# A change to a kernel

A Trainium2 kernel in Tile for eight cores. Each change is traced through the code before it is run; then its result is given, and at the end why.

## The inputs

From the reference program:

~~~python
kernel_name = 'mk_sandwich_d1_jaxref_r8_2447eb'
~~~

The reference program's inputs, by name, type and shape, before any split over the cores:

~~~text
L0_attn_x: bfloat16 [4, 512, 256]
L0_attn_w_qkv: bfloat16 [768, 256]
L0_attn_b_qkv: bfloat16 [768]
L0_attn_w_out: bfloat16 [256, 256]
L0_attn_b_out: bfloat16 [256]
L0_ffn_W1: bfloat16 [1024, 256]
L0_ffn_W2: bfloat16 [256, 1024]
L0_ffn_W3: bfloat16 [1024, 256]
~~~

## The kernel

This version passes the check below.

~~~python
from contextlib import ExitStack
import numpy as np
import ml_dtypes
import concourse.bass as bass
import concourse.tile as tile
from concourse import mybir
from concourse.replica_groups import (
    PhysicalAddress,
    get_dma_mask_from_physical,
    logical_to_physical_core_id,
)
BF = mybir.dt.bfloat16
F32 = mybir.dt.float32
ACT = mybir.ActivationFunctionType
ALU = mybir.AluOpType
NP_BF = ml_dtypes.bfloat16
EPS = 1e-5
def input_shard_spec():
    return {
        "L0_attn_x": (("core_a", "core_b"), None, None),
        "L0_ffn_W1": (("core_a", "core_b", "hbm"), None),
        "L0_ffn_W2": (("core_a", "core_b", "hbm"), None),
        "L0_ffn_W3": (("core_a", "core_b", "hbm"), None),
    }
C_ID, C_R, C_H, C_ONE, C_I32 = 0, 128, 256, 384, 448
N_CA = 448 + 8 * 256
B_MASK, B_SEL, B_CS = 0, 128, 192
N_CB = 192 + 1024
def _had(n):
    had = np.array([[1.0]])
    while had.shape[0] < n:
        had = np.block([[had, had], [had, -had]])
    return had
def _const_a():
    a = np.zeros((128, N_CA), np.float32)
    a[:, C_ID:C_ID + 128] = np.eye(128)
    for i in range(64):
        a[2 * i + 1, C_R + 2 * i] = -1.0
        a[2 * i, C_R + 2 * i + 1] = 1.0
    a[:, C_H:C_H + 128] = _had(128) / 32.0
    a[:, C_ONE:C_ONE + 16] = 1.0
    a[:, C_ONE + 48:C_ONE + 64] = 1.0
    h8 = _had(8)
    for s in range(8):
        for o in range(8):
            a[:32, C_I32 + s * 256 + o * 32:C_I32 + s * 256 + (o + 1) * 32] = h8[o, s] * np.eye(32)
    return a.astype(NP_BF)
def _rope(pos):
    freqs = 10000.0 ** (-np.arange(8, dtype=np.float64) / 8)
    th = freqs[(np.arange(128) % 16) // 2][:, None] * pos[None, :]
    return np.cos(th), np.sin(th)
def _const_cs():
    c, s = _rope(np.arange(512.0))
    return np.concatenate([c, s], axis=1).astype(NP_BF)
def _const_b():
    out = np.zeros((2, 128, N_CB), np.float32)
    for p in range(2):
        c, s_ = _rope(2.0 * np.arange(256) + p)
        odd = (np.arange(128) // 16) % 2
        for T in range(2):
            for v in range(2):
                for s, tab in enumerate((c, s_)):
                    o = B_CS + T * 512 + v * 256 + s * 128
                    out[p, :, o:o + 128] = tab[:, T * 128:(T + 1) * 128] * (odd == v)[:, None]
        m = np.arange(128)[:, None] <= 2 * np.arange(64)[None, :] + p
        out[p, :, B_MASK:B_MASK + 64] = m
        out[p, :, B_MASK + 64:B_MASK + 128] = m
        for i in range(64):
            out[p, 2 * i + p, B_SEL + i] = 1.0
    return out.astype(NP_BF)
def kernel(tc, ins, outs):
    nc = tc.nc
    x, wqkv, bqkv = ins["L0_attn_x"], ins["L0_attn_w_qkv"], ins["L0_attn_b_qkv"]
    wout, bout = ins["L0_attn_w_out"], ins["L0_attn_b_out"]
    w1, w2, w3 = ins["L0_ffn_W1"], ins["L0_ffn_W2"], ins["L0_ffn_W3"]
    out = outs[0]
    ca_d = nc.inline_tensor(_const_a(), name="const_a")
    cs_d = nc.inline_tensor(_const_cs(), name="const_cs")
    cb_d = nc.inline_tensor(_const_b(), name="const_b")
    GROUPS = [list(range(8))]
    E = mybir.EngineType
    ALL = {E.PE, E.Activation, E.DVE, E.Pool, E.SP}
    with ExitStack() as st:
        sb = st.enter_context(tc.sbuf_pool(name="sb", bufs=1))
        wk = st.enter_context(tc.sbuf_pool(name="wk", bufs=2))
        ps = st.enter_context(tc.psum_pool(name="ps", bufs=1))
        manual = ExitStack()
        manual.enter_context(tc.manual_schedule(engines=ALL))
        def psS(dt=F32, shape=(128, 2, 512)):
            return ps.tile(list(shape), dt, name="psS", tag="S", bufs=2)
        def psP(dt=F32, shape=(128, 512)):
            return ps.tile(list(shape), dt, name="psP", tag="P", bufs=2)
        def psC(dt=F32, shape=(128, 512)):
            return ps.tile(list(shape), dt, name="psC", tag="C", bufs=2)
        xk = sb.tile([128, 4, 256], BF, name="xk")
        xs = x[0, :, :].rearrange("(t p) d -> p t d", p=128)
        ca = sb.tile([128, C_I32], BF, name="ca")
        ca8 = sb.tile([32, 2048], BF, name="ca8")
        cb = sb.tile([128, N_CB], BF, name="cb")
        cs = sb.tile([128, 2, 512], BF, name="cs")
        brow = sb.tile([128, 512], BF, name="brow")
        bqk = sb.tile([128, 512], BF, name="bqk")
        bcol = sb.tile([128, 2], BF, name="bcol")
        w13 = sb.tile([128, 2, 256], BF, name="w13")
        w2c = sb.tile([32, 1024], BF, name="w2c")
        wo = sb.tile([128, 2, 256], BF, name="wo")
        borow = sb.tile([1, 256], BF, name="borow")
        xr = sb.tile([128, 2, 256], BF, name="xr")
        csv = cs_d[:, :].rearrange("p (s t) -> p s t", s=2)
        wqv = wqkv[:, :].rearrange("(two g f) d -> f g two d", f=128, g=2)
        wq = sb.tile([128, 2, 2, 256], BF, name="wq")
        wv = sb.tile([128, 2, 256], BF, name="wv")
        nc.gpsimd.memset(brow[:], 0.0)
        nc.gpsimd.memset(bqk[:], 0.0)
        nc.sync.dma_start(out=xk[:, 0:2, :], in_=xs[:, 0:2, :])
        nc.scalar.dma_start(out=ca[:, 0:256], in_=ca_d[:, 0:256])
        nc.scalar.dma_start(out=wq[:, 0, :, :], in_=wqv[:, 0, 0:2, :])
        nc.scalar.dma_start(out=wq[:, 1, :, :], in_=wqv[:, 1, 0:2, :])
        nc.scalar.preload_act_table_set("natural_log_exp_and_others")
        pid = nc.sync.partition_id()
        par = pid % 2
        cbp = cb_d[bass.ds(par, 1), :, :].rearrange("o p c -> (o p) c")
        nc.sync.dma_start(out=cb[:, 0:B_CS + 512], in_=cbp[:, 0:B_CS + 512])
        nc.sync.dma_start(out=brow[0:1, :], in_=bqkv[0:512].rearrange("(o f) -> o f", o=1))
        nc.sync.dma_start(out=cs[:, :, 0:256], in_=csv[:, :, 0:256])
        nc.sync.dma_start(out=xk[:, 2:4, :], in_=xs[:, 2:4, :])
        nc.sync.dma_start(out=w13[:, 0, :], in_=w1[:, :])
        nc.sync.dma_start(out=w13[:, 1, :], in_=w3[:, :])
        nc.sync.dma_start(out=w2c[:], in_=w2[:, :])
        nc.sync.dma_start(out=ca8[:], in_=ca_d[0:32, C_I32:])
        nc.sync.dma_start(out=wv[:], in_=wqkv[512:768, :].rearrange("(r f) d -> f r d", f=128))
        nc.sync.dma_start(out=ca[:, 256:C_I32], in_=ca_d[:, 256:C_I32])
        nc.sync.dma_start(out=cs[:, :, 256:512], in_=csv[:, :, 256:512])
        nc.sync.dma_start(out=cb[:, B_CS + 512:], in_=cbp[:, B_CS + 512:])
        nc.sync.dma_start(out=wo[:], in_=wout[:, :].rearrange("(r f) d -> f r d", f=128))
        nc.sync.dma_start(out=borow[:], in_=bout[:].rearrange("(o f) -> o f", o=1))
        with nc.allow_non_contiguous_dma(reason="small bias columns"):
            nc.sync.dma_start(out=bcol[:], in_=bqkv[512:768].rearrange("(r f) -> f r", f=128))
        nc.sync.dma_start(
            out=xr[:],
            in_=x[0, :, :].rearrange("(T q two) d -> q T two d", T=2, q=128, two=2)[:, :, bass.ds(par, 1), :].rearrange("q T o d -> q T (o d)"),
        )
        ident = ca[:, C_ID:C_ID + 128]
        warm = sb.tile([128, 512], BF, name="warm")
        nc.vector.memset(warm[:], 0.0)
        onerow = sb.tile([128, 256], BF, name="onerow")
        nc.vector.memset(onerow[:], 1.0)
        eps_t = sb.tile([128, 1], F32, name="eps_t")
        nc.vector.memset(eps_t[:], EPS)
        vp = sb.tile([128, 4, 16, 32], BF, name="vp")
        nc.gpsimd.memset(vp[:], 0.0)
        mhalf = sb.tile([128, 2], F32, name="mhalf")
        nc.gpsimd.memset(mhalf[:], -0.5)
        def warm_pe(n, p=None):
            p = psP() if p is None else p
            for _ in range(n):
                nc.tensor.matmul(p[:], warm[:, 0:128], warm[:], start=True, stop=True)
        def warm_s(n, cnt):
            for i in range(cnt):
                nc.tensor.matmul(pS[n][:, i % 2, 448:512], warm[:, 0:128], warm[:, 0:64], start=True, stop=True)
        def ln_rstd(mv, n, name):
            rs = wk.tile([128, n], F32, name="rs_" + name)
            nc.gpsimd.tensor_scalar(rs[:], mv[:, :, 1], EPS, None, ALU.add)
            nc.gpsimd.tensor_tensor(rs[:], rs[:], mhalf[:, 0:n], ALU.pow)
            return rs
        def ln_bn(src_list, name):
            n = len(src_list)
            stt = wk.tile([128, n, 6], F32, name="bst_" + name)
            mv = wk.tile([128, n, 2], F32, name="mv_" + name)
            for i, s in enumerate(src_list):
                nc.vector.bn_stats(stt[:, i, :], s)
            for i in range(n):
                nc.vector.bn_aggr(mv[:, i, :], stt[:, i, :])
            return mv
        def ln_rstd_act(mv, n, name):
            lnv = wk.tile([128, n], F32, name="lnv_" + name)
            nc.scalar.activation(lnv[:], mv[:, :, 1], ACT.Ln, bias=eps_t[:])
            rs = wk.tile([128, n], F32, name="rs_" + name)
            nc.scalar.activation(rs[:], lnv[:], ACT.Exp, scale=-0.5)
            return rs
        wT = sb.tile([128, 2, 2, 2, 256], BF, name="wT")
        def prep_wqk_mm(g):
            pw = psS(F32, (128, 2, 2, 256))
            for k in range(2):
                for w in range(2):
                    nc.tensor.matmul(pw[:, k, w, :], wq[:, g, w, k * 128:(k + 1) * 128], ca[:, C_ID:C_ID + 256], start=True, stop=True)
            return pw
        wvT = sb.tile([128, 2, 256], BF, name="wvT")
        def prep_wv():
            p = psC(BF, (128, 2, 256))
            for k in range(2):
                for r in range(2):
                    nc.tensor.transpose(p[:, k, r * 128:(r + 1) * 128], wv[:, r, k * 128:(k + 1) * 128], ident)
            return p
        def prep_bias():
            pr = lambda ap, o: ap.rearrange("p (f two) -> p f two", two=2)[:, :, o]
            nc.gpsimd.tensor_scalar(pr(bqk[0:1, :], 0), pr(brow[0:1, :], 1), -1.0, None, ALU.mult)
            nc.gpsimd.tensor_copy(pr(bqk[0:1, :], 1), pr(brow[0:1, :], 0))
        def brw(s, r):
            return (brow, bqk)[s][:, r * 128:(r + 1) * 128]
        xT = sb.tile([128, 2, 4, 192], BF, name="xT")
        idsel = cb[:, B_SEL:B_SEL + 64]
        def front_xh(T, mv, rs):
            xh = wk.tile([128, 2, 256], BF, name="xh", tag="xh")
            for i in range(2):
                nc.vector.tensor_scalar(xh[:, i, :], xk[:, 2 * T + i, :], mv[:, i, 0:1], rs[:, i:i + 1], ALU.subtract, ALU.mult)
            return xh
        def front_xT_mm(xh, i, p):
            for k in range(2):
                nc.tensor.matmul(p[:, k, 0:128], xh[:, i, k * 128:(k + 1) * 128], ident, start=True, stop=True)
                nc.tensor.matmul(p[:, k, 128:192], xh[:, i, k * 128:(k + 1) * 128], idsel, start=True, stop=True)
            return p
        kT = sb.tile([128, 2, 512], BF, name="kT")
        qT = sb.tile([128, 2, 2, 256], BF, name="qT")
        csO = [cb[:, B_CS + T * 512:B_CS + (T + 1) * 512].rearrange("p (v s t) -> p v s t", v=2, s=2) for T in range(2)]
        def q_mm(T, g, p):
            for s in range(2):
                nc.tensor.matmul(p[:, s, :], brw(s, g), onerow[:, 0:128], start=True, stop=False)
                for k in range(2):
                    nc.tensor.matmul(p[:, s, :], wT[:, g, k, 0, s * 128:(s + 1) * 128], xT[:, k, 2 * T:2 * T + 2, 128:192], start=False, stop=(k == 1))
            return p
        def q_rope1(T, g, p):
            tq = wk.tile([128, 2, 2, 128], BF, name="tq", tag="tq")
            nc.vector.tensor_tensor(tq[:], p[:].unsqueeze(1).to_broadcast([128, 2, 2, 128]), csO[T], ALU.mult)
            return tq
        def q_rope2(T, g, tq, eng):
            eng.tensor_tensor(qT[:, g, :, T * 128:(T + 1) * 128], tq[:, :, 0, :], tq[:, :, 1, :], ALU.add)
        def k_mm(T, g, p):
            for s in range(2):
                nc.tensor.matmul(p[:, s, :], brw(s, 2 + g), onerow[:], start=True, stop=False)
                for k in range(2):
                    nc.tensor.matmul(p[:, s, :], wT[:, g, k, 1, s * 128:(s + 1) * 128], xT[:, k, 2 * T:2 * T + 2, 0:128], start=False, stop=(k == 1))
            return p
        def k_rope1(T, g, p):
            tk = wk.tile([128, 2, 256], BF, name="tk", tag="tk")
            nc.vector.tensor_tensor(tk[:], p[:], cs[:, :, T * 256:(T + 1) * 256], ALU.mult)
            return tk
        def k_rope2(T, g, tk, eng):
            eng.tensor_tensor(kT[:, g, T * 256:(T + 1) * 256], tk[:, 0, :], tk[:, 1, :], ALU.add)
        def v_mm(T, p):
            for i in range(2):
                for k in range(2):
                    nc.tensor.matmul(p[:, i, :], xT[:, k, 2 * T + i, 0:128], wvT[:, k, :], start=(k == 0), stop=(k == 1))
            return p
        def v_copy(T, p):
            for v in range(2):
                nc.scalar.copy(
                    vp[:, 2 * T:2 * T + 2, :, :].rearrange("p t (h v) c -> p t h v c", v=2)[:, :, :, v, 16 * v:16 * v + 16],
                    p[:].rearrange("p t (h v c) -> p t h v c", v=2, c=16)[:, :, :, v, :],
                )
        mask2 = cb[:, B_MASK:B_MASK + 128]
        aT = sb.tile([128, 2, 256], BF, name="aT")
        onesv = [ca[:, C_ONE:C_ONE + 32], ca[:, C_ONE + 32:C_ONE + 64]]
        BLK = (
            ((1, 64, 64, 0), (0, 0, 128, 64)),
            ((0, 128, 128, 0), (1, 128, 128, 128), (3, 192, 64, 256), (2, 128, 128, 320)),
        )
        PVO = ((0, 1), (0, 1, 2, 3))
        def scores(T, g, v, pS, ip, base):
            for kt, q0, n, off in BLK[T]:
                for ii in range(2):
                    i = 2 * ip + ii
                    sl = slice(32 * i, 32 * i + 32)
                    nc.tensor.matmul(pS[:, ii, base + off:base + off + n], kT[sl, g, kt * 128:(kt + 1) * 128], qT[sl, g, v, q0:q0 + n], start=True, stop=True, tile_position=(32 * i, 0))
        def pv(T, g, v, po, pl, ips, pts, base, first, last):
            blks = {b[0]: b for b in BLK[T]}
            for kt in PVO[T]:
                _, q0, n, off = blks[kt]
                qs = slice(q0 - 128 * T, q0 - 128 * T + n)
                for w in range(2):
                    for ip, p in zip(ips, pts):
                        for ii in range(2):
                            i = 2 * ip + ii
                            sl = slice(32 * i, 32 * i + 32)
                            h = g * 8 + 2 * i + v
                            f, l = first and kt == PVO[T][0], last and kt == PVO[T][-1]
                            lhs = (vp[:, kt, h, :], onesv[v])[w]
                            nc.tensor.matmul((po, pl)[w][sl, qs], lhs, p[:, ii, base + off:base + off + n], start=f, stop=l, tile_position=(0, 32 * i))
        def normalize(T, g):
            po, pl = acc[T, g]
            rl = wk.tile([128, 128], F32, name="rl", tag="rl")
            nc.vector.reciprocal(rl[:], pl[:])
            nc.vector.tensor_tensor(aT[:, g, T * 128:(T + 1) * 128], po[:], rl[:], ALU.mult)
        STEPS = [(0, g, None, ip) for g in range(2) for ip in range(2)] + [(1, g, v, ip) for g in range(2) for v in range(2) for ip in range(2)]
        pS, pt, acc = {}, {}, {}
        def s_mm(n):
            T, g, v, ip = STEPS[n]
            pS[n] = psS()
            if T == 0:
                for v in range(2):
                    scores(0, g, v, pS[n], ip, 192 * v)
            else:
                scores(1, g, v, pS[n], ip, 0)
        def s_exp(n):
            T, g, v, ip = STEPS[n]
            w = 384 if T == 0 else 448
            p = pt[n] = wk.tile([128, 2, w], BF, name=f"pt{T}", tag=f"pt{T}", bufs=4)
            nc.scalar.activation(p[:], pS[n][:, :, 0:w], ACT.Exp, scale=0.25)
        def s_mask(n, eng):
            T, g, v, ip = STEPS[n]
            p = pt[n]
            if T == 0:
                m = p[:].rearrange("p i (v c) -> p (i v) c", v=2)[:, :, 0:128]
                eng.tensor_tensor(m, m, mask2.unsqueeze(1).to_broadcast([128, 4, 128]), ALU.mult)
            else:
                eng.tensor_tensor(p[:, :, 256:384], p[:, :, 256:384], mask2.unsqueeze(1).to_broadcast([128, 2, 128]), ALU.mult)
        def s_pv2(n):
            T, g, v, ip = STEPS[n]
            if (T, g) not in acc:
                acc[T, g] = (psP(F32, (128, 128)), psP(F32, (128, 128)))
            po, pl = acc[T, g]
            two = [pt[n - 1], pt[n]]
            if T == 0:
                for v in range(2):
                    pv(0, g, v, po, pl, [0, 1], two, 192 * v, v == 0, v == 1)
            else:
                pv(1, g, v, po, pl, [0, 1], two, 0, v == 0, v == 1)
        mine = sb.tile([128, 768], BF, name="mine")
        every = sb.tile([128, 8, 768], BF, name="every")
        def prep_w13():
            p = psS(BF, (128, 2, 1024))[:, 0, 0:512]
            for k in range(2):
                for w in range(2):
                    c = k * 256 + w * 128
                    nc.tensor.transpose(p[:, c:c + 128], w13[:, w, k * 128:(k + 1) * 128], ident)
            return p
        def prep_w2():
            pu = psS()[:, 0, 0:256]
            for s in range(8):
                nc.tensor.matmul(pu, w2c[:, s * 128:(s + 1) * 128], ca8[:, s * 256:(s + 1) * 256], start=(s == 0), stop=(s == 7))
            return pu
        def prep_w2b(u2):
            pu2 = psC(F32, (128, 256))
            nc.tensor.matmul(pu2[:], ca[:, C_H:C_H + 128], u2[:], start=True, stop=True)
            return pu2
        share = {}
        def share_start():
            share["st"] = ExitStack()
            cc = share["cc"] = share["st"].enter_context(tc.collective(replica_groups=GROUPS, shared_outs=[every[:]], sems=1))
            share["inc"] = cc.remote_dma_broadcast_einops(every[:], mine[:], remote_sem=cc.sems[0], repeat="R p f -> S p R f")
        def share_wait():
            cc = share["cc"]
            cc.wait_inc(cc.sems[0], share["inc"], acquire=[every[:]])
            share["st"].close()
        woT = sb.tile([128, 2, 256], BF, name="woT")
        brow2 = sb.tile([1, 256], BF, name="brow2")
        def prep_wo():
            p = psC(BF, (128, 2, 256))
            for k in range(2):
                for r in range(2):
                    nc.tensor.transpose(p[:, k, r * 128:(r + 1) * 128], wo[:, r, k * 128:(k + 1) * 128], ident)
            nc.vector.tensor_copy(woT[:], p[:])
        def prep_bo():
            pb = psC(F32, (1, 256))
            for k in range(2):
                nc.tensor.matmul(pb[:], bcol[:, k:k + 1], woT[:, k, :], start=(k == 0), stop=(k == 1))
            nc.vector.tensor_tensor(brow2[:], pb[:], borow[:], ALU.add)
        x1 = sb.tile([128, 2, 256], BF, name="x1")
        fin = sb.tile([128, 2, 256], BF, name="fin")
        def chain(T):
            def ln_rstd1(mv, name):
                return ln_rstd(mv, 1, name) if name != "l41" else ln_rstd_act(mv, 1, name)
            py = psC(F32, (128, 256)) if T == 0 else psP(F32, (128, 256))
            nc.tensor.matmul(py[:], onerow[0:1, 0:128], brow2[:], start=True, stop=False)
            for k in range(2):
                nc.tensor.matmul(py[:], aT[:, k, T * 128:(T + 1) * 128], woT[:, k, :], start=False, stop=(k == 1))
            mv = ln_bn([py[:]], f"l2{T}")
            rs = ln_rstd1(mv, f"l2{T}")
            yield
            t1 = wk.tile([128, 256], BF, name="t1", tag="t1")
            nc.vector.tensor_scalar(t1[:], py[:], mv[:, 0, 0:1], rs[:], ALU.subtract, ALU.mult)
            nc.vector.tensor_tensor(x1[:, T, :], t1[:], xr[:, T, :], ALU.add)
            mv = ln_bn([x1[:, T, :]], f"l3{T}")
            rs = ln_rstd1(mv, f"l3{T}")
            yield
            z = wk.tile([128, 256], BF, name="z", tag="z")
            nc.vector.tensor_scalar(z[:], x1[:, T, :], mv[:, 0, 0:1], rs[:], ALU.subtract, ALU.mult)
            pz = psC(BF, (128, 2, 128))
            for k in range(2):
                nc.tensor.transpose(pz[:, k, :], z[:, k * 128:(k + 1) * 128], ident)
            zT = wk.tile([128, 2, 128], BF, name="zT", tag="zT")
            nc.vector.tensor_copy(zT[:], pz[:])
            yield
            hid = wk.tile([128, 8, 128], BF, name="hid", tag="hid")
            for jp in range(4):
                pg = psC(F32, (128, 2, 2, 128)) if T == 0 else psS(F32, (128, 2, 2, 256))[:, :, :, 0:128]
                for w in range(2):
                    for jj in range(2):
                        for k in range(2):
                            c = k * 256 + w * 128
                            nc.tensor.matmul(pg[:, w, jj, :], every[:, 2 * jp + jj, c:c + 128], zT[:, k, :], start=(k == 0), stop=(k == 1))
                hj = hid[:, 2 * jp:2 * jp + 2, :]
                sg = wk.tile([128, 2, 128], BF, name="sg", tag="sg")
                nc.scalar.activation(sg[:], pg[:, 0, :, :], ACT.Silu)
                nc.vector.tensor_tensor(hj, pg[:, 1, :, :], sg[:], ALU.mult)
                yield
            if T == 1:
                nc.scalar.preload_act_table_set("natural_log_exp_and_others")
            pd = psC(F32, (128, 256)) if T == 0 else psP(F32, (128, 256))
            for j in range(8):
                nc.tensor.matmul(pd[:], hid[:, j, :], every[:, :, 512 + j * 32:512 + (j + 1) * 32], start=(j == 0), stop=(j == 7))
            mv = ln_bn([pd[:]], f"l4{T}")
            rs = ln_rstd1(mv, f"l4{T}")
            yield
            t2 = wk.tile([128, 256], BF, name="t2", tag="t2")
            nc.vector.tensor_scalar(t2[:], pd[:], mv[:, 0, 0:1], rs[:], ALU.subtract, ALU.mult)
            nc.vector.tensor_tensor(fin[:, T, :], t2[:], x1[:, T, :], ALU.add)
            yield
        V = nc.vector
        G = nc.gpsimd
        warm_pe(6)
        mv0 = ln_bn([xk[:, 0, :], xk[:, 1, :]], "l10")
        rs0 = ln_rstd_act(mv0, 2, "l10")
        pw0 = prep_wqk_mm(0)
        nc.scalar.copy(wT[:, 0, 0, :, :], pw0[:, 0, :, :])
        nc.scalar.copy(wT[:, 0, 1, :, :], pw0[:, 1, :, :])
        prep_bias()
        xh0 = front_xh(0, mv0, rs0)
        px0 = front_xT_mm(xh0, 0, psP(F32, (128, 2, 192)))
        px1 = front_xT_mm(xh0, 1, psP(F32, (128, 2, 192)))
        V.tensor_copy(xT[:, :, 0, :], px0[:])
        nc.scalar.copy(xT[:, :, 1, :], px1[:])
        pw1 = prep_wqk_mm(1)
        nc.scalar.copy(wT[:, 1, 0, :, :], pw1[:, 0, :, :])
        nc.scalar.copy(wT[:, 1, 1, :, :], pw1[:, 1, :, :])
        nc.scalar.preload_act_table_set("exp_and_others")
        mv1 = ln_bn([xk[:, 2, :], xk[:, 3, :]], "l11")
        rs1 = ln_rstd(mv1, 2, "l11")
        pk = k_mm(0, 0, psP(F32, (128, 2, 256)))
        pq = q_mm(0, 0, psC(F32, (128, 2, 128)))
        pk1 = k_mm(0, 1, psP(F32, (128, 2, 256)))
        pq1 = q_mm(0, 1, psC(F32, (128, 2, 128)))
        tk = k_rope1(0, 0, pk)
        tq = q_rope1(0, 0, pq)
        k_rope2(0, 0, tk, V)
        q_rope2(0, 0, tq, V)
        p13 = prep_w13()
        nc.scalar.copy(mine[:, 0:512], p13)
        pu = prep_w2()
        u2 = wk.tile([128, 256], BF, name="u2", tag="u2", bufs=1)
        nc.scalar.copy(u2[:], pu)
        s_mm(0)
        warm_s(0, 6)
        s_mm(1)
        warm_s(1, 6)
        tk1 = k_rope1(0, 1, pk1)
        tq1 = q_rope1(0, 1, pq1)
        k_rope2(0, 1, tk1, V)
        q_rope2(0, 1, tq1, V)
        pwv = prep_wv()
        s_exp(0)
        nc.scalar.copy(wvT[:], pwv[:])
        pu2 = prep_w2b(u2)
        s_mask(0, V)
        xh1 = front_xh(1, mv1, rs1)
        s_exp(1)
        nc.scalar.copy(mine[:, 512:768], pu2[:])
        share_start()
        s_mm(2)
        pv0 = v_mm(0, psC(F32, (128, 2, 256)))
        v_copy(0, pv0)
        s_mask(1, V)
        px2 = front_xT_mm(xh1, 0, psC(F32, (128, 2, 192)))
        s_exp(2)
        s_mm(3)
        nc.scalar.copy(xT[:, :, 2, :], px2[:])
        px3 = front_xT_mm(xh1, 1, psC(F32, (128, 2, 192)))
        V.tensor_copy(xT[:, :, 3, :], px3[:])
        s_pv2(1)
        s_exp(3)
        pk = k_mm(1, 0, psC(F32, (128, 2, 256)))
        pq = q_mm(1, 0, psC(F32, (128, 2, 128)))
        s_mask(2, V)
        tk = k_rope1(1, 0, pk)
        tq = q_rope1(1, 0, pq)
        k_rope2(1, 0, tk, V)
        q_rope2(1, 0, tq, V)
        s_mm(4)
        s_mask(3, V)
        s_mm(5)
        warm_s(5, 8)
        normalize(0, 0)
        pk1 = k_mm(1, 1, psC(F32, (128, 2, 256)))
        pq1 = q_mm(1, 1, psC(F32, (128, 2, 128)))
        s_pv2(3)
        s_exp(4)
        s_mask(4, G)
        tk1 = k_rope1(1, 1, pk1)
        tq1 = q_rope1(1, 1, pq1)
        pv1 = v_mm(1, psC(F32, (128, 2, 256)))
        v_copy(1, pv1)
        k_rope2(1, 1, tk1, V)
        q_rope2(1, 1, tq1, V)
        s_mm(6)
        s_exp(5)
        s_mask(5, G)
        normalize(0, 1)
        prep_wo()
        s_mm(7)
        s_exp(6)
        s_pv2(5)
        prep_bo()
        s_mm(8)
        c0 = chain(0)
        s_mask(6, V)
        s_exp(7)
        next(c0)
        s_mask(7, V)
        s_mm(9)
        s_pv2(7)
        s_exp(8)
        s_mask(8, V)
        s_mm(10)
        normalize(1, 0)
        s_exp(9)
        s_mask(9, V)
        s_mm(11)
        s_pv2(9)
        next(c0)
        s_exp(10)
        s_mask(10, V)
        s_exp(11)
        nc.scalar.preload_act_table_set("silu_and_others")
        share_wait()
        s_mask(11, V)
        s_pv2(11)
        warm_pe(2, psC())
        next(c0)
        normalize(1, 1)
        warm_pe(2, psC())
        next(c0)
        c1 = chain(1)
        next(c1)
        next(c0)
        next(c0)
        next(c1)
        next(c0)
        next(c0)
        warm_pe(3)
        next(c1)
        next(c1)
        next(c1)
        next(c0)
        for _ in c1:
            pass
        manual.close()
        fin_all = sb.tile([128, 4, 2, 2, 256], BF, name="fin_all")
        with tc.collective(replica_groups=GROUPS, shared_outs=[fin_all[:]], sems=1) as cc:
            for arm in tc.SwitchCoreId([mybir.EngineType.Pool, mybir.EngineType.SP, mybir.EngineType.Activation]):
                rank = arm.logical % 8
                node = arm.pa.node_id
                if rank == 0:
                    total = 0
                    dst = logical_to_physical_core_id(arm.logical, node)
                    for r in range(1, 8):
                        src = logical_to_physical_core_id(arm.logical + r, node)
                        total += 2 * bin(get_dma_mask_from_physical(src, dst)).count("1")
                    cc.wait_entry_barrier(synchronizes=[fin_all[:]])
                    ov = out[:, :, :].rearrange("b (T q two) d -> q (b T) two d", T=2, q=128, two=2)
                    nc.sync.dma_start(out=ov[:, 0:2, 0, :], in_=fin[:])
                    cc.wait_inc(cc.sems[0], total, acquire=[fin_all[:]])
                    fv = fin_all[:].rearrange("q b T p d -> q (b T) p d")
                    nc.scalar.dma_start(out=ov[:, 2:5, :, :], in_=fv[:, 2:5, :, :])
                    nc.sync.dma_start(out=ov[:, 0:2, 1, :], in_=fv[:, 0:2, 1, :])
                    nc.sync.dma_start(out=ov[:, 5:8, :, :], in_=fv[:, 5:8, :, :])
                else:
                    dst = logical_to_physical_core_id(arm.logical - rank, node)
                    pa = PhysicalAddress.from_phys(dst, node_id=node)
                    for T in range(2):
                        cc.remote_dma(
                            fin_all[:, rank // 2, T, rank % 2, :],
                            fin[:, T, :],
                            remote_sem=cc.sems[0],
                            pid=pa.pnc,
                            routing_id=pa.rid,
                            dma_engine_mask=get_dma_mask_from_physical(arm.pa.phys, dst),
                        )
~~~

## The check

Each version is built for the chip and then run in the instruction-level simulator with its race detector on. The run must end, and the outputs must be finite and agree with the reference within bounds. A version can fail by a data race, a semaphore race, a deadlock, NaN or inf, wrong values, a read of memory that it has not written, or a refusal by the build. The simulator fills memory that was never written with NaN and refuses most reads of bytes that still belong to an earlier tile. Tile gives a tile its slot at its first write; tiles of one tag take their slots in the order in which the code first writes them, while other ready work may be reordered; a deadlock over slots is found when the kernel is built.

## Change 1, to the kernel above

~~~diff
--- before.py
+++ after.py
@@ -88,10 +88,8 @@
         manual.enter_context(tc.manual_schedule(engines=ALL))
         def psS(dt=F32, shape=(128, 2, 512)):
             return ps.tile(list(shape), dt, name="psS", tag="S", bufs=2)
-        def psP(dt=F32, shape=(128, 512)):
-            return ps.tile(list(shape), dt, name="psP", tag="P", bufs=2)
-        def psC(dt=F32, shape=(128, 512)):
-            return ps.tile(list(shape), dt, name="psC", tag="C", bufs=2)
+        def psB(dt=F32, shape=(128, 512)):
+            return ps.tile(list(shape), dt, name="psB", tag="B", bufs=4)
         xk = sb.tile([128, 4, 256], BF, name="xk")
         xs = x[0, :, :].rearrange("(t p) d -> p t d", p=128)
         ca = sb.tile([128, C_I32], BF, name="ca")
@@ -152,7 +150,7 @@
         mhalf = sb.tile([128, 2], F32, name="mhalf")
         nc.gpsimd.memset(mhalf[:], -0.5)
         def warm_pe(n, p=None):
-            p = psP() if p is None else p
+            p = psB() if p is None else p
             for _ in range(n):
                 nc.tensor.matmul(p[:], warm[:, 0:128], warm[:], start=True, stop=True)
         def warm_s(n, cnt):
@@ -186,12 +184,6 @@
                     nc.tensor.matmul(pw[:, k, w, :], wq[:, g, w, k * 128:(k + 1) * 128], ca[:, C_ID:C_ID + 256], start=True, stop=True)
             return pw
         wvT = sb.tile([128, 2, 256], BF, name="wvT")
-        def prep_wv():
-            p = psC(BF, (128, 2, 256))
-            for k in range(2):
-                for r in range(2):
-                    nc.tensor.transpose(p[:, k, r * 128:(r + 1) * 128], wv[:, r, k * 128:(k + 1) * 128], ident)
-            return p
         def prep_bias():
             pr = lambda ap, o: ap.rearrange("p (f two) -> p f two", two=2)[:, :, o]
             nc.gpsimd.tensor_scalar(pr(bqk[0:1, :], 0), pr(brow[0:1, :], 1), -1.0, None, ALU.mult)
@@ -307,7 +299,7 @@
         def s_pv2(n):
             T, g, v, ip = STEPS[n]
             if (T, g) not in acc:
-                acc[T, g] = (psP(F32, (128, 128)), psP(F32, (128, 128)))
+                acc[T, g] = (psB(F32, (128, 128)), psB(F32, (128, 128)))
             po, pl = acc[T, g]
             two = [pt[n - 1], pt[n]]
             if T == 0:
@@ -317,22 +309,24 @@
                 pv(1, g, v, po, pl, [0, 1], two, 0, v == 0, v == 1)
         mine = sb.tile([128, 768], BF, name="mine")
         every = sb.tile([128, 8, 768], BF, name="every")
-        def prep_w13():
-            p = psS(BF, (128, 2, 1024))[:, 0, 0:512]
+        def prep_tr():
+            p = psB(BF, (128, 1024))
             for k in range(2):
                 for w in range(2):
                     c = k * 256 + w * 128
                     nc.tensor.transpose(p[:, c:c + 128], w13[:, w, k * 128:(k + 1) * 128], ident)
+            for k in range(2):
+                for r in range(2):
+                    c = 512 + k * 256 + r * 128
+                    nc.tensor.transpose(p[:, c:c + 128], wv[:, r, k * 128:(k + 1) * 128], ident)
             return p
         def prep_w2():
-            pu = psS()[:, 0, 0:256]
+            pu = psB(F32, (128, 2, 256))
             for s in range(8):
-                nc.tensor.matmul(pu, w2c[:, s * 128:(s + 1) * 128], ca8[:, s * 256:(s + 1) * 256], start=(s == 0), stop=(s == 7))
+                nc.tensor.matmul(pu[:, 0, :], w2c[:, s * 128:(s + 1) * 128], ca8[:, s * 256:(s + 1) * 256], start=(s == 0), stop=(s == 7))
             return pu
-        def prep_w2b(u2):
-            pu2 = psC(F32, (128, 256))
-            nc.tensor.matmul(pu2[:], ca[:, C_H:C_H + 128], u2[:], start=True, stop=True)
-            return pu2
+        def prep_w2b(u2, pu):
+            nc.tensor.matmul(pu[:, 1, :], ca[:, C_H:C_H + 128], u2[:], start=True, stop=True)
         share = {}
         def share_start():
             share["st"] = ExitStack()
@@ -345,13 +339,13 @@
         woT = sb.tile([128, 2, 256], BF, name="woT")
         brow2 = sb.tile([1, 256], BF, name="brow2")
         def prep_wo():
-            p = psC(BF, (128, 2, 256))
+            p = psB(BF, (128, 2, 256))
             for k in range(2):
                 for r in range(2):
                     nc.tensor.transpose(p[:, k, r * 128:(r + 1) * 128], wo[:, r, k * 128:(k + 1) * 128], ident)
             nc.vector.tensor_copy(woT[:], p[:])
         def prep_bo():
-            pb = psC(F32, (1, 256))
+            pb = psB(F32, (1, 256))
             for k in range(2):
                 nc.tensor.matmul(pb[:], bcol[:, k:k + 1], woT[:, k, :], start=(k == 0), stop=(k == 1))
             nc.vector.tensor_tensor(brow2[:], pb[:], borow[:], ALU.add)
@@ -360,7 +354,7 @@
         def chain(T):
             def ln_rstd1(mv, name):
                 return ln_rstd(mv, 1, name) if name != "l41" else ln_rstd_act(mv, 1, name)
-            py = psC(F32, (128, 256)) if T == 0 else psP(F32, (128, 256))
+            py = psB(F32, (128, 256)) if T == 0 else psB(F32, (128, 256))
             nc.tensor.matmul(py[:], onerow[0:1, 0:128], brow2[:], start=True, stop=False)
             for k in range(2):
                 nc.tensor.matmul(py[:], aT[:, k, T * 128:(T + 1) * 128], woT[:, k, :], start=False, stop=(k == 1))
@@ -375,7 +369,7 @@
             yield
             z = wk.tile([128, 256], BF, name="z", tag="z")
             nc.vector.tensor_scalar(z[:], x1[:, T, :], mv[:, 0, 0:1], rs[:], ALU.subtract, ALU.mult)
-            pz = psC(BF, (128, 2, 128))
+            pz = psB(BF, (128, 2, 128))
             for k in range(2):
                 nc.tensor.transpose(pz[:, k, :], z[:, k * 128:(k + 1) * 128], ident)
             zT = wk.tile([128, 2, 128], BF, name="zT", tag="zT")
@@ -383,7 +377,7 @@
             yield
             hid = wk.tile([128, 8, 128], BF, name="hid", tag="hid")
             for jp in range(4):
-                pg = psC(F32, (128, 2, 2, 128)) if T == 0 else psS(F32, (128, 2, 2, 256))[:, :, :, 0:128]
+                pg = psB(F32, (128, 2, 2, 128)) if T == 0 else psS(F32, (128, 2, 2, 256))[:, :, :, 0:128]
                 for w in range(2):
                     for jj in range(2):
                         for k in range(2):
@@ -396,7 +390,7 @@
                 yield
             if T == 1:
                 nc.scalar.preload_act_table_set("natural_log_exp_and_others")
-            pd = psC(F32, (128, 256)) if T == 0 else psP(F32, (128, 256))
+            pd = psB(F32, (128, 256)) if T == 0 else psB(F32, (128, 256))
             for j in range(8):
                 nc.tensor.matmul(pd[:], hid[:, j, :], every[:, :, 512 + j * 32:512 + (j + 1) * 32], start=(j == 0), stop=(j == 7))
             mv = ln_bn([pd[:]], f"l4{T}")
@@ -416,118 +410,112 @@
         nc.scalar.copy(wT[:, 0, 1, :, :], pw0[:, 1, :, :])
         prep_bias()
         xh0 = front_xh(0, mv0, rs0)
-        px0 = front_xT_mm(xh0, 0, psP(F32, (128, 2, 192)))
-        px1 = front_xT_mm(xh0, 1, psP(F32, (128, 2, 192)))
+        px0 = front_xT_mm(xh0, 0, psB(F32, (128, 2, 192)))
+        px1 = front_xT_mm(xh0, 1, psB(F32, (128, 2, 192)))
         V.tensor_copy(xT[:, :, 0, :], px0[:])
         nc.scalar.copy(xT[:, :, 1, :], px1[:])
         pw1 = prep_wqk_mm(1)
         nc.scalar.copy(wT[:, 1, 0, :, :], pw1[:, 0, :, :])
         nc.scalar.copy(wT[:, 1, 1, :, :], pw1[:, 1, :, :])
-        nc.scalar.preload_act_table_set("exp_and_others")
         mv1 = ln_bn([xk[:, 2, :], xk[:, 3, :]], "l11")
         rs1 = ln_rstd(mv1, 2, "l11")
-        pk = k_mm(0, 0, psP(F32, (128, 2, 256)))
-        pq = q_mm(0, 0, psC(F32, (128, 2, 128)))
-        pk1 = k_mm(0, 1, psP(F32, (128, 2, 256)))
-        pq1 = q_mm(0, 1, psC(F32, (128, 2, 128)))
+        pk = k_mm(0, 0, psB(F32, (128, 2, 256)))
+        pq = q_mm(0, 0, psB(F32, (128, 2, 128)))
+        ptr = prep_tr()
+        nc.scalar.copy(mine[:, 0:512], ptr[:, 0:512])
+        nc.scalar.copy(wvT[:], ptr[:, 512:1024].rearrange("p (k f) -> p k f", k=2))
         tk = k_rope1(0, 0, pk)
         tq = q_rope1(0, 0, pq)
         k_rope2(0, 0, tk, V)
         q_rope2(0, 0, tq, V)
-        p13 = prep_w13()
-        nc.scalar.copy(mine[:, 0:512], p13)
-        pu = prep_w2()
-        u2 = wk.tile([128, 256], BF, name="u2", tag="u2", bufs=1)
-        nc.scalar.copy(u2[:], pu)
+        pk1 = k_mm(0, 1, psB(F32, (128, 2, 256)))
+        pq1 = q_mm(0, 1, psB(F32, (128, 2, 128)))
+        xh1 = front_xh(1, mv1, rs1)
         s_mm(0)
-        warm_s(0, 6)
+        warm_s(0, 4)
         s_mm(1)
-        warm_s(1, 6)
+        warm_s(1, 4)
         tk1 = k_rope1(0, 1, pk1)
         tq1 = q_rope1(0, 1, pq1)
+        s_exp(0)
+        px2 = front_xT_mm(xh1, 0, psB(F32, (128, 2, 192)))
+        px3 = front_xT_mm(xh1, 1, psB(F32, (128, 2, 192)))
+        nc.scalar.copy(xT[:, :, 2, :], px2[:])
+        nc.scalar.copy(xT[:, :, 3, :], px3[:])
         k_rope2(0, 1, tk1, V)
         q_rope2(0, 1, tq1, V)
-        pwv = prep_wv()
-        s_exp(0)
-        nc.scalar.copy(wvT[:], pwv[:])
-        pu2 = prep_w2b(u2)
+        s_exp(1)
+        pv0 = v_mm(0, psB(F32, (128, 2, 256)))
+        v_copy(0, pv0)
         s_mask(0, V)
-        xh1 = front_xh(1, mv1, rs1)
-        s_exp(1)
-        nc.scalar.copy(mine[:, 512:768], pu2[:])
+        s_mask(1, V)
+        pu = prep_w2()
+        s_mm(2)
+        u2 = wk.tile([128, 256], BF, name="u2", tag="u2", bufs=1)
+        nc.scalar.copy(u2[:], pu[:, 0, :])
+        s_exp(2)
+        pk = k_mm(1, 0, psB(F32, (128, 2, 256)))
+        pq = q_mm(1, 0, psB(F32, (128, 2, 128)))
+        s_mm(3)
+        prep_w2b(u2, pu)
+        nc.scalar.copy(mine[:, 512:768], pu[:, 1, :])
         share_start()
-        s_mm(2)
-        pv0 = v_mm(0, psC(F32, (128, 2, 256)))
-        v_copy(0, pv0)
-        s_mask(1, V)
-        px2 = front_xT_mm(xh1, 0, psC(F32, (128, 2, 192)))
-        s_exp(2)
-        s_mm(3)
-        nc.scalar.copy(xT[:, :, 2, :], px2[:])
-        px3 = front_xT_mm(xh1, 1, psC(F32, (128, 2, 192)))
-        V.tensor_copy(xT[:, :, 3, :], px3[:])
-        s_pv2(1)
         s_exp(3)
-        pk = k_mm(1, 0, psC(F32, (128, 2, 256)))
-        pq = q_mm(1, 0, psC(F32, (128, 2, 128)))
-        s_mask(2, V)
         tk = k_rope1(1, 0, pk)
         tq = q_rope1(1, 0, pq)
         k_rope2(1, 0, tk, V)
         q_rope2(1, 0, tq, V)
+        s_pv2(1)
         s_mm(4)
+        s_mm(5)
+        pv1 = v_mm(1, psB(F32, (128, 2, 256)))
+        v_copy(1, pv1)
+        s_exp(4)
+        s_mask(2, V)
         s_mask(3, V)
-        s_mm(5)
-        warm_s(5, 8)
         normalize(0, 0)
-        pk1 = k_mm(1, 1, psC(F32, (128, 2, 256)))
-        pq1 = q_mm(1, 1, psC(F32, (128, 2, 128)))
+        pk1 = k_mm(1, 1, psB(F32, (128, 2, 256)))
         s_pv2(3)
-        s_exp(4)
+        pq1 = q_mm(1, 1, psB(F32, (128, 2, 128)))
+        s_exp(5)
         s_mask(4, G)
+        s_mm(6)
+        s_mask(5, G)
+        normalize(0, 1)
         tk1 = k_rope1(1, 1, pk1)
         tq1 = q_rope1(1, 1, pq1)
-        pv1 = v_mm(1, psC(F32, (128, 2, 256)))
-        v_copy(1, pv1)
         k_rope2(1, 1, tk1, V)
         q_rope2(1, 1, tq1, V)
-        s_mm(6)
-        s_exp(5)
-        s_mask(5, G)
-        normalize(0, 1)
+        s_exp(6)
+        s_mm(7)
         prep_wo()
-        s_mm(7)
-        s_exp(6)
+        s_exp(7)
         s_pv2(5)
+        s_mm(8)
         prep_bo()
-        s_mm(8)
         c0 = chain(0)
         s_mask(6, V)
-        s_exp(7)
-        next(c0)
         s_mask(7, V)
+        s_exp(8)
+        next(c0)
         s_mm(9)
         s_pv2(7)
-        s_exp(8)
+        s_exp(9)
         s_mask(8, V)
         s_mm(10)
         normalize(1, 0)
-        s_exp(9)
         s_mask(9, V)
+        s_exp(10)
         s_mm(11)
         s_pv2(9)
         next(c0)
-        s_exp(10)
+        s_exp(11)
         s_mask(10, V)
-        s_exp(11)
         nc.scalar.preload_act_table_set("silu_and_others")
         share_wait()
         s_mask(11, V)
         s_pv2(11)
-        warm_pe(2, psC())
-        next(c0)
         normalize(1, 1)
-        warm_pe(2, psC())
         next(c0)
         c1 = chain(1)
         next(c1)
~~~

### Trace

1. The diff, in order.
   - Tags P (2 bufs) and C (2 bufs) become one tag B with 4 bufs. Tag S is kept.
   - `warm_pe` now draws from B.
   - `prep_wv` and `prep_w13` merge into `prep_tr`, one BF (128,1024) tile.
   - Accumulators, `prep_wo`, `prep_bo` and chain tiles move to B.
   - `prep_w2` and `prep_w2b` share one `pu` tile.
   - The preload of `exp_and_others` is dropped.
   - The main schedule is reordered, `warm_s` counts change, and the tail loses two `warm_pe(2, psC())` calls and a `next(c0)`.

2. PSUM space. S holds 2 tiles of 2×512×4 = 4096 B, so 8 KiB. B holds 4 banks of 2 KiB, so 8 KiB. The sum is 16 KiB per partition, exactly the size of PSUM. `ptr` is 1024×2 = 2048 B, one bank, and `pu` is 2×256×4 = 2048 B. All fit.

3. Can the B slots deadlock? B tiles in first-write order:
   - 0 warm, 1 px0, 2 px1, 3 pk, 4 pq, 5 ptr, 6 pk1, 7 pq1.
   - 8 px2, 9 px3, 10 pv0, 11 pu, 12 pk, 13 pq, 14/15 acc(0,0).
   - 16 pv1, 17 pk1, 18/19 acc(0,1), 20 pq1, 21 wo, 22/23 acc(1,0), 24 bo, 25 py0, 26/27 acc(1,1), 28 pz0.

   For tile 5, tile 1's slot comes free: its `V.tensor_copy` is earlier. For tile 8, the slot of tile 4 comes free: it is read by `q_rope1(0, 0, pq)` earlier. For tile 15, the slot of pu (11) comes free: its last read `mine[:, 512:768]` precedes `s_pv2(1)`.

   The tightest point is tile 20. Tiles 17, 18, 19 and 20 are all live there, which makes four. Tile 16 was emptied by `v_copy(1, pv1)` before it. Tile 21 needs one slot of 17 to 20; `normalize(0, 1)` and `k_rope1(1, 1, pk1)` free three of them before `prep_wo()`. Tiles 26/27 need only one slot of 22/23, freed by `normalize(1, 0)`, since tile 24 is already read by the add in `prep_bo`. No write waits for a reader that stands later in the code.

4. S slots: `s_mm(n)` needs `s_exp(n-2)` earlier. `s_mm(2)` follows `s_exp(0)`, `s_mm(5)` follows `s_exp(3)`, `s_mm(7)` follows `s_exp(5)`, and `s_mm(11)` follows `s_exp(9)`. `pt1` has 4 bufs: `s_exp(8)` needs pt 4 released by `s_pv2(5)`, which precedes it, and `s_exp(10)` needs `s_pv2(7)`, which also precedes it.

5. Operands of the moved work.
   - `s_mm(2)` uses g=1 of T=0, written by `k_rope2(0, 1, tk1, V)` before it.
   - `s_mm(4)` uses the T=1, g=0 ropes, which are before it.
   - `s_mm(8)` uses the g=1 ropes, before it.
   - `v_mm(0)` reads `wvT`, copied from `ptr` earlier.
   - `v_mm(1)` reads `xT` columns 2 and 3, copied by the two scalar copies.
   - `s_pv2(1)` follows masks 0 and 1 and `v_copy(0, pv0)`.

   Each read has its writer above it.

6. Does the second group in `pu` damage the first? `nc.tensor.matmul(pu[:, 1, :], ...)` with start=True clears written-bits over the whole bank, not data, as the Trainium skill's PSUM page states. The group in `pu[:, 0, :]` is finished by then, because its result feeds `u2`. In `prep_tr` the transposes accumulate nothing, and their runs are 128 elements at even offsets, so the packed bank is sound.

7. The dropped table preload: `natural_log_exp_and_others` holds exp as well as ln, per the Trainium skill's ScalarE page, so `s_exp` keeps a valid function. The `silu_and_others` preload stays.

8. Does `chain(0)` still run to its end? Its segments end at these yields: (1) after py and l2; (2) after x1 and l3; (3) after zT; (4) to (7) in the loop over `jp`; (8) after pd and l4; (9) after `nc.vector.tensor_tensor(fin[:, T, :], t2[:], x1[:, T, :], ALU.add)`. The write of `fin[:, 0, :]` therefore needs the ninth `next(c0)`.

9. Calls in the passing code. Before `c1 = chain(1)`: after `s_exp(7)`, after `s_pv2(9)`, after the first `warm_pe(2, psC())`, and after the second, which is four. After it: two following `next(c1)`, two following the next `next(c1)`, and one before `for _ in c1`, which is five. The total is nine.

10. Calls in the changed code. Before `c1`: after `s_exp(8)`, after `s_pv2(9)`, and after `normalize(1, 1)`, which is three. The removed line `next(c0)` between `s_pv2(11)` and `normalize(1, 1)` has no replacement; the removed one after `s_exp(7)` is replaced by the one after `s_exp(8)`. The tail is untouched, with five. The total is eight.

11. Eight calls stop c0 at the yield after `rs = ln_rstd1(mv, f"l4{T}")`. The loop `for _ in c1:` drains only c1. `t2` for T=0 and the add into `fin[:, 0, :]` are never emitted. `chain(1)` writes only `fin[:, 1, :]`.

12. Who reads that half? On rank 0, `nc.sync.dma_start(out=ov[:, 0:2, 0, :], in_=fin[:])` reads both halves. On the others, `fin[:, T, :]` for T=0 goes out through `cc.remote_dma`. `fin` is one tile in `sb` with bufs=1, and no other line writes its first 256 columns. Those bytes are never written and hold the simulator's NaN fill.

13. Other effects of the missing segment: pd0 keeps its readers `bn_stats` and `bn_aggr`, so its slot still comes free, and no later tile waits on the missing add. Nothing fails before the final sends.

14. Weighing: slots, banks, tables and moved operands close. The missing ninth step is certain on every schedule and every core. The final DMAs would read half of `fin` that was never written, and if that read were let through, the NaN would appear in the output. The read comes first, so the forecast is a read of unwritten memory, with NaN as the neighbouring form of the same fault.

Verdict before the run: it reads memory that it has not written, or goes out of bounds (chance of passing: 3 in 100).

### Result

The version read memory that it had not written, or went out of bounds.

~~~text
concourse.bass_interp.WorkerFailure: Worker process crashed during simulation: 1 (exit code 1)
Worker 1 raised RuntimeError: Attempt to read data for sbuf tensor fin_166 (id: 37) accessed memory that's partially uninitialized
~~~

## Trying a fix

Steps 10 to 12 already found this fault. The message's `fin_166` (id: 37) is the tile `fin`, and "partially uninitialized" matches its one unwritten half. Worker 1 is only the process that raised it. The repair must supply the ninth `next(c0)`; its original place is free.

~~~diff
--- before.py
+++ after.py
@@ -516,4 +516,5 @@
         s_mask(11, V)
         s_pv2(11)
+        next(c0)
         normalize(1, 1)
         next(c0)
~~~

Nine calls bring `chain(0)` to its add into `fin[:, 0, :]`. The restored call before `normalize(1, 1)` puts only `pz` beside the two accumulators of (1, 1), three of the four B slots, since the tiles of `prep_bo` and `py` are already read. Later B tiles each find an emptied slot. What remains is a wrong value or a race that the crash hid, because no output had been compared; the moved operands traced sound, so that risk is small. Chance of passing: 93 in 100.

The patched version passed the check.

The passed check confirms that nine `next(c0)` calls leave no half of `fin` unwritten and that the rest of change 1 holds; the patched version was not run on a chip. The patch cures the fault: it emits the missing ninth segment, moves c0's third to eighth segments one call earlier, and adds no explicit wait. It gives up one removal of the change: c0's third segment stands before `normalize(1, 1)` again. A ninth call just before `for _ in c1:` would be another place.

## Why change 1 failed

A generator's code after a yield runs only when the generator is advanced again, so a segment that no `next` reaches emits no instruction; this rule is Python's, applied to `chain`. Before the change the nine calls on c0 protected the write of the first half of `fin`, since no loop drains c0 as `for _ in c1:` drains c1. A chip would be harmed too (not run): the code sends never-computed bytes as output.

The trace in hindsight. Steps 8 to 12 decided it, and their three counts recount correctly. The message confirms that a part of `fin` was read unwritten; which half follows from the code.

Step 13 is false where it says "pd0 keeps its readers `bn_stats` and `bn_aggr`". `bn_aggr` reads `stt[:, i, :]`, so `bn_stats` is pd0's only reader in the failing version. The slot still comes free.

Step 3 stops its listing at tile 28, so its claim that no write waits for a later reader was not traced for the tail tiles. The patched version, which keeps the B tag with 4 bufs, passed, so its slots close there too, and no second fault showed.

To carry over. When a change reorders a schedule that emits a generator's segments by separate `next` calls, count the calls against the yields for each generator, and check that the last segment, which here writes the output tile, is still emitted.
